# A change to a kernel

A Trainium2 kernel in raw Bass. Each change is traced through the code before it is run; then its result is given, and at the end why.

## The inputs

From the reference program:

~~~python
kernel_name = 'mk_adj_preln_d1_adj_r2_6c73da'
_drawn_inputs = setup_inputs
def setup_inputs(seed: int=0):
    np.random.seed(seed)
    _w = jnp.asarray
    def _rec_inputs():
        import jax
        import jax.numpy as jnp
        _gk = jax.random.key(seed)
        x = -0.0005207 + 1.001 * jax.random.normal(jax.random.fold_in(_gk, 1), (16, 512, 128), jnp.float32)
        _a = jax.random.bernoulli(jax.random.fold_in(_gk, 2), 0.03125, (16, 512, 512))
        _a = jnp.logical_or(_a, jnp.swapaxes(_a, -1, -2))
        _a = jnp.logical_or(_a, jnp.eye(512, dtype=bool))
        _af = _a.astype(jnp.float32)
        _af = _af * jax.random.uniform(jax.random.fold_in(_gk, 3), (16, 512, 512), jnp.float32, 0.05, 1)
        adj = _af
        return (x, adj)
    x, adj = _rec_inputs()
    def _L0_gnn_setup():
        import jax, jax.numpy as jnp
        import numpy as np
        B, N, F = (8, 512, 128)
        OUT, REL = (128, 16)
        NADJ = 7
        key = jax.random.key(seed)
        k0, k1, k2, k3, k4 = jax.random.split(key, 5)
        features = jax.random.normal(k0, (B, N, F), dtype=jnp.float32)
        A1 = jax.random.uniform(k1, (B, N, N), dtype=jnp.float32)
        A2 = jax.random.uniform(k2, (B, N, N), dtype=jnp.float32)
        W = jax.random.normal(k3, (NADJ, F + REL, OUT), dtype=jnp.float32) * 0.05
        W_edges = jnp.ones((NADJ, REL), dtype=jnp.float32)
        b = jax.random.uniform(k4, (N, OUT), dtype=jnp.float32, minval=-0.05, maxval=0.05)
        return {'features': features, 'A1': A1, 'A2': A2, 'W': W, 'W_edges': W_edges, 'b': b}
    _L0_gnn_all = _L0_gnn_setup()
    _L0_gnn_in = {k: v for k, v in _L0_gnn_all.items() if k in ('W', 'W_edges', 'b')}
    del _L0_gnn_all
    return {'x': x, 'adj': adj, 'L0_gnn_W': _L0_gnn_in['W'], 'L0_gnn_W_edges': _L0_gnn_in['W_edges'], 'L0_gnn_b': _L0_gnn_in['b']}
def setup_inputs(seed=0):
    import zlib
    import numpy as np
    out = dict(_drawn_inputs(seed))
    spreads = {'L0_gnn_W_edges': (1.0, 0.2)}
    factors = {'L0_gnn_b': 8.0}
    for name, (base, spread) in spreads.items():
        noise = np.random.default_rng([zlib.crc32(name.encode()), seed]).standard_normal(out[name].shape)
        drawn = base * np.exp(spread * noise) if base else spread * noise
        out[name] = jnp.asarray(drawn.astype(out[name].dtype))
    for name, factor in factors.items():
        out[name] = (out[name] * factor).astype(out[name].dtype)
    return out
~~~

## The kernel

This version passes the check below. Parts that the changes do not touch are left out, as marked.

~~~python
from contextlib import ExitStack
import concourse.bass as bass
from concourse import mybir
def gnn_layer(nc, x, adj, W, W_edges, bias, out):
    fp32 = mybir.dt.float32
    fp32r = mybir.dt.float32r
    ALU = mybir.AluOpType
    ACT = mybir.ActivationFunctionType
    B, N, F = x.shape
    R, FE, O = W.shape
    REL = FE - F
    P = 128
    C = N // P
    EPS = 1e-5
    W_DVE = R // 2
# ... lines 16 to 22 stand in the diff
    with ctx:
        def sb(name, shape, dt=fp32):
            return ctx.enter_context(nc.sbuf_tensor(name, shape, dt))
        def bank(name):
            return ctx.enter_context(nc.psum_tensor(name, [P, N], fp32))
        def sem(name):
            return ctx.enter_context(nc.semaphore(name))
        def pair(make, name, *args):
            return [make(f"{name}{q}", *args) for q in range(2)]
        ident = sb("ident", [P, P])
        minus_half, eps, minus_one = (sb(s, [P, C]) for s in ("minus_half", "eps", "minus_one"))
        w_sb = sb("w_sb", [P, R, O])
        w_hi = sb("w_hi", [P, R, O], fp32r)
        w_lo = sb("w_lo", [P, R, O], fp32r)
        we_sb = sb("we_sb", [R * REL, O])
        wedge = sb("wedge", [R * REL, 1])
        own_relation = sb("own_relation", [R * REL, R])
        wedge_cols = sb("wedge_cols", [R * REL, R])
        c_col = sb("c_col", [P, R])
        bias_sb = sb("bias_sb", [P, C, O])
        warm = sb("warm", [P, N], fp32r)
# ... lines 44 to 50 left out
        h_sb = pair(sb, "h_sb", [P, C, F])
        h_hi = pair(sb, "h_hi", [P, C, F], fp32r)
        h_lo = pair(sb, "h_lo", [P, C, F], fp32r)
        ht_hi = pair(sb, "ht_hi", [P, N], fp32r)
        ht_lo = pair(sb, "ht_lo", [P, N], fp32r)
        stats = pair(sb, "stats", [P, C, 6])
        mean_var = pair(sb, "mean_var", [P, C, 2])
        var_eps = pair(sb, "var_eps", [P, C])
# ... lines 59 to 68 stand in the diff
        bwd_lo = sb("bwd_lo", [P, N], fp32r)
# ... lines 70 to 82 stand in the diff
            sem(s) for s in ("w_loaded", "we_loaded", "wedge_loaded", "bias_loaded"))
# ... lines 84 to 91 stand in the diff
        h0_ready, h0_hi_ready, h0_lo_ready = sem("h0_ready"), sem("h0_hi_ready"), sem("h0_lo_ready")
        c_multiplied, c_ready = sem("c_multiplied"), sem("c_ready")
        w_hi_ready, w_lo_ready = sem("w_hi_ready"), sem("w_lo_ready")
        bn_done, mean_var_ready, ve_ready, rstd_ready, shift_ready = (
            sem(s) for s in ("bn_done", "mean_var_ready", "ve_ready", "rstd_ready", "shift_ready"))
        h_ready, h_hi_ready, h_lo_ready = sem("h_ready"), sem("h_hi_ready"), sem("h_lo_ready")
        h_turned, ht_hi_ready, ht_lo_ready = sem("h_turned"), sem("ht_hi_ready"), sem("ht_lo_ready")
        a_hi_ready = [sem(f"a_hi_ready{j}") for j in range(C)]
        a_lo_ready = [sem(f"a_lo_ready{j}") for j in range(C)]
# ... lines 101 to 106 stand in the diff
        filled = {r: sem(f"filled{r}") for r in (*FWD, *BWD)}
        rel_done = [sem(f"rel_done{r}") for r in range(R)]
        joined = [sem(f"joined{r}") for r in range(R)]
        best_turned, out_ready = sem("best_turned"), sem("out_ready")
        half_filled, half_done, half_joined, half_turned, half_out_ready = (
            sem(s) for s in ("half_filled", "half_done", "half_joined", "half_turned", "half_out_ready"))
        def wait(eng, semaphore, count):
            if not isinstance(count, int) or count > 0:
                eng.wait_ge(semaphore, count)
        def after(k, q):
# ... lines 117 to 124 stand in the diff
                step(k, 0, 2)
                step(k, 1, 2)
            step(PAIRS - 1, 0, 1)
            step(PAIRS - 1, 1, 0)
        block = ctx.enter_context(nc.Block())
        @block.sync
        def _(sp):
# ... lines 132 to 135 left out
            def reload_x(k, q):
                b = 2 * k + q
                sp.wait_ge(h_ready, b + 1)
                sp.wait_ge(xb_ready, b + 1)
                load_x(k + 1, q)
            def reload_a(k, q):
                b = 2 * k + q
                sp.wait_ge(a_turned[C - 1], b + 1)
# ... lines 144 to 180 stand in the diff
            load_x(0, 1)
            sp.dma_start(we_sb[:], W[:, F:FE, :]).then_inc(we_loaded, 16)
            with nc.allow_non_contiguous_dma(reason="a few hundred bytes, once"):
                sp.dma_start(wedge[:], W_edges.rearrange("r (d one) -> (r d) one", one=1)).then_inc(wedge_loaded, 16)
            for j in range(C):
# ... lines 186 to 205 stand in the diff
                sp.dma_start(out[B - 1, half * HALF:(half + 1) * HALF, :].rearrange("(j p) o -> p j o", p=P),
                             o_sb[1][:, half * C // 2:(half + 1) * C // 2, :]).then_inc(out_stored[1], 16)
            sp.wait_ge(out_stored[0], 16 * PAIRS)
            sp.wait_ge(out_stored[1], 16 * (PAIRS + 1))
        @block.gpsimd
        def _(pool):
            def reciprocal_std(k, q):
                b = 2 * k + q
                pool.wait_ge(mean_var_ready, b + 1)
                wait(pool, h_ready, b - 1)
                pool.tensor_tensor(var_eps[q][:], mean_var[q][:, :, 1], eps[:], ALU.add)
                pool.tensor_tensor(neg_mean[q][:], mean_var[q][:, :, 0], minus_one[:], ALU.mult).then_inc(ve_ready, 1)
                pool.wait_ge(ve_ready, b + 1)
                pool.tensor_tensor(rstd[q][:], var_eps[q][:], minus_half[:], ALU.pow).then_inc(rstd_ready, 1)
                pool.wait_ge(rstd_ready, b + 1)
                pool.tensor_tensor(shift[q][:], neg_mean[q][:], rstd[q][:], ALU.mult).then_inc(shift_ready, 1)
            def split_a(k, q, j):
                b = 2 * k + q
                pool.wait_ge(a_hi_ready[j], b + 1)
                wait(pool, bwd_done, b - 1)
                pool.tensor_tensor(a_lo[q][:, j, :], a_sb[q][:, j, :], a_hi[q][:, j, :].bitcast(fp32),
                                   ALU.subtract).then_inc(a_lo_ready[j], 1)
            def split_h(k, q):
                b = 2 * k + q
                pool.wait_ge(h_hi_ready, b + 1)
                wait(pool, fwd_done, b - 1)
                wait(pool, bwd_done, b - 1)
                pool.tensor_tensor(h_lo[q][:], h_sb[q][:], h_hi[q][:].bitcast(fp32),
                                   ALU.subtract).then_inc(h_lo_ready, 1)
            def add_bias(k, q):
                b = 2 * k + q
                pool.wait_ge(x_loaded[q], 16 * (k + 1))
                wait(pool, out_ready, b - 1)
                pool.tensor_tensor(xb_sb[q][:], x_sb[q][:], bias_sb[:], ALU.add).then_inc(xb_ready, 1)
            def first_step():
                ahead = (0, 1)
# ... lines 242 to 268 stand in the diff
            pool.memset(minus_one[:], -1.0).then_inc(consts_ready, 1)
            pool.wait_ge(ident_zeroed, 1)
            pool.affine_select(out=ident[:], in_=ident[:], compare_op=ALU.not_equal, fill=1.0, base=0,
# ... lines 272 to 275 left out
            for j in range(1, C):
                chunk, last = h_sb[0][:, j, :], j == C - 1
                pool.wait_ge(h_hi_ready if last else h0_hi_ready, 1 if last else j + 1)
                pool.tensor_tensor(h_lo[0][:, j, :], chunk, h_hi[0][:, j, :].bitcast(fp32),
                                   ALU.subtract).then_inc(h_lo_ready if last else h0_lo_ready, 1)
            first_step()
            later_batches(pool, step)
        @block.scalar
        def _(act):
            def round_a(k, q, j):
# ... lines 286 to 301 stand in the diff
                act.wait_ge(shift_ready, b + 1)
                wait(act, h_lo_ready, b - 1)
                wait(act, h_turned, b - 1)
                for j in range(C):
                    last = act.activation(h_sb[q][:, j, :], x_sb[q][:, j, :], ACT.Relu,
                                          bias=shift[q][:, j:j + 1], scale=rstd[q][:, j:j + 1])
                last.then_inc(h_ready, 1)
            def round_ht(k, q):
# ... lines 310 to 316 stand in the diff
                wait(act, rel_done[FWD[-1]], b)
                act.activation(fwd_hi[:], fwd_ps[:], ACT.Copy).then_inc(fwd_hi_ready, 1)
            def round_bwd(k, q):
                b = 2 * k + q
# ... lines 321 to 338 stand in the diff
                act.wait_ge(w_loaded, 16)
# ... lines 340 to 384 stand in the diff
                               scale=rstd[0][:, j:j + 1]).then_inc(h_ready if j == C - 1 else h0_ready, 1)
            for j in range(C - 1):
                round_a(0, 0, j)
# ... lines 388 to 391 left out
            round_a(0, 0, C - 1)
            for i in range(C):
                round_at(0, 0, i)
            round_ht(0, 0)
# ... lines 396 to 411 stand in the diff
                dve.wait_ge(x_loaded[q], 16 * (k + 1))
                for j in range(C):
                    last = dve.bn_stats(stats[q][:, j, :], x_sb[q][:, j, :])
                last.then_inc(bn_done, 1)
            def mean_and_variance(q):
                for j in range(C):
                    last = dve.bn_aggr(mean_var[q][:, j, :], stats[q][:, j, :])
# ... lines 419 to 425 left out
            def split_at(k, q, i):
                b = 2 * k + q
                dve.wait_ge(at_hi_ready[i], b + 1)
                wait(dve, fwd_done, b - 1)
                dve.tensor_tensor(at_lo[q][:, i, :], at_bank(b, i)[:], at_hi[q][:, i, :].bitcast(fp32),
                                  ALU.subtract).then_inc(at_lo_ready[i], 1)
            def split_ht(k, q):
# ... lines 433 to 439 stand in the diff
                dve.tensor_tensor(fwd_lo[:], fwd_ps[:], fwd_hi[:].bitcast(fp32),
                                  ALU.subtract).then_inc(fwd_lo_ready, 1)
            def split_bwd(k, q):
                dve.wait_ge(bwd_hi_ready, 2 * k + q + 1)
                dve.tensor_tensor(bwd_lo[:], bwd_ps[:], bwd_hi[:].bitcast(fp32),
# ... lines 445 to 451 stand in the diff
                    dve.scalar_tensor_tensor(out=best[q][:], in0=held[:], scalar=c_col[:, r:r + 1],
                                             in1=best[q][:], op0=ALU.add, op1=ALU.max).then_inc(joined[r], 1)
                else:
                    dve.tensor_tensor(best[q][:], held[:], best[q][:], ALU.max).then_inc(joined[r], 1)
            def finish(k, q):
                b = 2 * k + q
# ... lines 458 to 464 stand in the diff
                dve.wait_ge(w_hi_ready, 1)
                dve.tensor_tensor(w_lo[:, :W_DVE, :], w_sb[:, :W_DVE, :], w_hi[:, :W_DVE, :].bitcast(fp32),
                                  ALU.subtract).then_inc(w_lo_ready, 1)
# ... lines 468 to 518 stand in the diff
                              mybir.AxisListType.X, ALU.add).then_inc(own_relation_ready, 1)
            moments(0, 0)
            dve.wait_ge(bn_done, 1)
# ... lines 522 to 525 left out
            def split_a(j):
                dve.wait_ge(a_hi_ready[j], 1)
                dve.tensor_tensor(a_lo[0][:, j, :], a_sb[0][:, j, :], a_hi[0][:, j, :].bitcast(fp32),
                                  ALU.subtract).then_inc(a_lo_ready[j], 1)
            def round_h_chunk(j):
                last = j == C - 1
# ... lines 532 to 548 left out
            dve.tensor_tensor(wedge_cols[:], wedge[:].to_broadcast([R * REL, R]), own_relation[:],
                              ALU.mult).then_inc(wedge_cols_ready, 1)
# ... lines 551 to 580 stand in the diff
            def turn_a(k, q, i):
# ... lines 582 to 585 left out
                if i >= 2:
                    pe.wait_ge(at_lo_ready[i - 2], b + 1)
                else:
                    pe.wait_ge(at_lo_ready[i + 2], b)
                for j in range(C):
                    last = pe.transpose(at_bank(b, i)[:, j * P:(j + 1) * P], a_sb[q][:, j, i * P:(i + 1) * P], ident[:])
                last.then_inc(a_turned[i], 1)
# ... lines 593 to 608 stand in the diff
                pe.matmul(out, w_hi_, m_lo, start=False, stop=False, skip_group_check=onto)
                return pe.matmul(out, w_lo_, m_hi, start=False, stop=stop, skip_group_check=onto)
            def bwd(k, q, j):
                b = 2 * k + q
                if isinstance(b, int) and b == 0 and j < C - 1:
# ... lines 614 to 622 left out
                last = passes(bwd_ps[:], h_hi[q][:, j, :], h_lo[q][:, j, :], a_hi[q][:, j, :], a_lo[q][:, j, :],
# ... lines 624 to 626 left out
            def fwd(k, q, i):
                b = 2 * k + q
                if i == 0:
                    pe.wait_ge(h_hi_ready, b + 1)
                    pe.wait_ge(h_lo_ready, b + 1)
                    wait(pe, fwd_lo_ready, b)
                pe.wait_ge(at_hi_ready[i], b + 1)
                pe.wait_ge(at_lo_ready[i], b + 1)
                last = passes(fwd_ps[:], h_hi[q][:, i, :], h_lo[q][:, i, :], at_hi[q][:, i, :], at_lo[q][:, i, :],
                              i == 0, i == C - 1)
                if i == C - 1:
                    last.then_inc(fwd_done, 1)
            def eye(k, q, r):
                b = 2 * k + q
# ... lines 641 to 656 stand in the diff
                    pe.wait_ge(fwd_hi_ready, b + 1)
                    pe.wait_ge(fwd_lo_ready, b + 1)
                else:
                    hi, lo = bwd_hi, bwd_lo
                    pe.wait_ge(bwd_hi_ready, b + 1)
                    pe.wait_ge(bwd_lo_ready, b + 1)
                passes(to[:], w_hi[:, r, :], w_lo[:, r, :], hi[:], lo[:], False, True, onto=True).then_inc(rel_done[r], 1)
            def first_step():
                ahead = (0, 1)
# ... lines 666 to 727 stand in the diff
                for i in range(C):
                    last = pe.transpose(at_bank(0, i)[:, j * P:(j + 1) * P], a_sb[0][:, j, i * P:(i + 1) * P], ident[:])
                    if j == C - 1:
                        last.then_inc(a_turned[i], 1)
# ... lines 732 to 752 stand in the diff
    import numpy as np
# ... lines 754 to 758 left out
    for name in _INS:
        a = np.ascontiguousarray(inputs[name])
        arrays[f"in_{name}"] = a
        args.append(nc.dram_tensor(f"in_{name}", a.shape, mybir.dt.from_np(a.dtype), kind="ExternalInput").ap())
# ... lines 763 to 766 left out
~~~

## The check

Each version is built for the chip and then run in the instruction-level simulator with its race detector on. The run must end, and the outputs must be finite and agree with the reference within bounds. A version can fail by a data race, a semaphore race, a deadlock, NaN or inf, wrong values, a read of memory that it has not written, or a refusal by the build. The simulator fills memory that was never written with NaN and refuses most reads of bytes that still belong to an earlier tile.

## Change 1, to the kernel above

~~~diff
--- before.py
+++ after.py
@@ -16,7 +16,9 @@
     WARM = 8
     FWD, BWD, EYE = (0, 1), (3, 4), (2, 5, 6)
     ORDER = (*EYE, *FWD, *BWD)
-    OTHER = {EYE[0]: 0, EYE[1]: 1, EYE[2]: 0, FWD[0]: 1, FWD[1]: 0, BWD[0]: 1, BWD[1]: 0}
+    BANK = {EYE[0]: 0, EYE[1]: 1, FWD[0]: 2, FWD[1]: 0, BWD[0]: 2, BWD[1]: 0, EYE[2]: 1}
+    SUMS_BANK = 1
+    S = 2 * C
     PAIRS = B // 2
     HALF = N // 2
     ctx = ExitStack()
@@ -59,10 +61,9 @@
         neg_mean = pair(sb, "neg_mean", [P, C])
         rstd = pair(sb, "rstd", [P, C])
         shift = pair(sb, "shift", [P, C])
-        fsum = pair(sb, "fsum", [P, C])
-        bsum = pair(sb, "bsum", [P, C])
-        fsum_all = pair(sb, "fsum_all", [P, N])
-        bsum_all = pair(sb, "bsum_all", [P, N])
+        sums = pair(sb, "sums", [P, 2, C])
+        sum_rows = pair(sb, "sum_rows", [S, P])
+        sum_all = pair(sb, "sum_all", [P, 2, N])
         fwd_hi = sb("fwd_hi", [P, N], fp32r)
         fwd_lo = sb("fwd_lo", [P, N], fp32r)
         bwd_hi = sb("bwd_hi", [P, N], fp32r)
@@ -70,13 +71,11 @@
         best = pair(sb, "best", [P, N])
         o_sb = pair(sb, "o_sb", [P, C, O])
         at_ps = pair(bank, "at_ps")
-        ht_ps = bank("ht_ps")
-        best_ps = bank("best_ps")
+        turn_ps = bank("turn_ps")
         fwd_ps = bank("fwd_ps")
         bwd_ps = bank("bwd_ps")
-        rel_ps = pair(bank, "rel_ps")
-        fsum_dram = [nc.dram_tensor(f"fsum_dram{q}", [C, P], fp32, kind="Internal").ap() for q in range(2)]
-        bsum_dram = [nc.dram_tensor(f"bsum_dram{q}", [C, P], fp32, kind="Internal").ap() for q in range(2)]
+        rel_ps = [bank(f"rel_ps{i}") for i in range(3)]
+        sums_dram = [nc.dram_tensor(f"sums_dram{q}", [S, P], fp32, kind="Internal").ap() for q in range(2)]
         def at_bank(b, i):
             return rel_ps[i] if isinstance(b, int) and b == 0 and i < 2 else at_ps[i % 2]
         w_loaded, we_loaded, wedge_loaded, bias_loaded = (
@@ -84,8 +83,7 @@
         a_loaded = [[sem(f"a_loaded{q}_{j}") for j in range(C)] for q in range(2)]
         x_loaded = pair(sem, "x_loaded")
         out_stored = pair(sem, "out_stored")
-        fsum_stored, fsum_spread = pair(sem, "fsum_stored"), pair(sem, "fsum_spread")
-        bsum_stored, bsum_spread = pair(sem, "bsum_stored"), pair(sem, "bsum_spread")
+        sums_stored, sums_spread = pair(sem, "sums_stored"), pair(sem, "sums_spread")
         ident_zeroed, ident_ready, consts_ready = sem("ident_zeroed"), sem("ident_ready"), sem("consts_ready")
         warm_zeroed = sem("warm_zeroed")
         own_relation_ready, wedge_cols_ready = sem("own_relation_ready"), sem("wedge_cols_ready")
@@ -101,6 +99,7 @@
         a_turned = [sem(f"a_turned{i}") for i in range(C)]
         at_hi_ready = [sem(f"at_hi_ready{i}") for i in range(C)]
         at_lo_ready = [sem(f"at_lo_ready{i}") for i in range(C)]
+        sums_turned, sum_rows_ready = sem("sums_turned"), sem("sum_rows_ready")
         xb_ready = sem("xb_ready")
         fwd_done, fwd_hi_ready, fwd_lo_ready = sem("fwd_done"), sem("fwd_hi_ready"), sem("fwd_lo_ready")
         bwd_done, bwd_hi_ready, bwd_lo_ready = sem("bwd_done"), sem("bwd_hi_ready"), sem("bwd_lo_ready")
@@ -117,8 +116,8 @@
             return (k, 1) if q == 0 else (k + 1, 0)
         def before(k, q):
             return (k, 0) if q == 1 else (k - 1, 1)
-        def rel_bank(q, r):
-            return rel_ps[(q + OTHER[r]) % 2]
+        def rel_bank(b, r):
+            return rel_ps[2] if isinstance(b, int) and b == 0 and r == EYE[2] else rel_ps[BANK[r]]
         def later_batches(eng, step):
             step(0, 1, 2)
             with eng.Fori(1, PAIRS - 1) as k:
@@ -144,37 +143,24 @@
                 for j in range(C):
                     sp.wait_ge(a_lo_ready[j], b + 1)
                     load_a(k + 1, q, j)
-            def store_fsum(k, q):
-                sp.wait_ge(a_hi_ready[C - 1], 2 * k + q + 1)
-                with nc.allow_non_contiguous_dma(reason="a word a row, 2 KB"):
-                    sp.dma_start(fsum_dram[q].rearrange("j p -> p j"), fsum[q][:]).then_inc(fsum_stored[q], 16)
-            def spread_fsum(k, q):
-                sp.wait_ge(fsum_stored[q], 16 * (k + 1))
-                sp.dma_start(fsum_all[q][:], fsum_dram[q].rearrange("j p -> (j p)").unsqueeze(0).to_broadcast([P, N])
-                             ).then_inc(fsum_spread[q], 16)
-            def store_bsum(k, q):
-                sp.wait_ge(at_hi_ready[C - 1], 2 * k + q + 1)
-                with nc.allow_non_contiguous_dma(reason="a word a row, 2 KB"):
-                    sp.dma_start(bsum_dram[q].rearrange("j p -> p j"), bsum[q][:]).then_inc(bsum_stored[q], 16)
-            def spread_bsum(k, q):
-                sp.wait_ge(bsum_stored[q], 16 * (k + 1))
-                sp.dma_start(bsum_all[q][:], bsum_dram[q].rearrange("j p -> (j p)").unsqueeze(0).to_broadcast([P, N])
-                             ).then_inc(bsum_spread[q], 16)
+            def spread_sums(k, q):
+                b = 2 * k + q
+                sp.wait_ge(sum_rows_ready, b + 1)
+                sp.dma_start(sums_dram[q][:, :], sum_rows[q][:]).then_inc(sums_stored[q], 16)
+                sp.wait_ge(sums_stored[q], 16 * (k + 1))
+                sp.dma_start(sum_all[q][:].rearrange("p t n -> p (t n)"),
+                             sums_dram[q].rearrange("s p -> (s p)").unsqueeze(0).to_broadcast([P, 2 * N])
+                             ).then_inc(sums_spread[q], 16)
             def store(k, q):
                 sp.wait_ge(out_ready, 2 * k + q + 1)
                 sp.dma_start(out[2 * k + q, :, :].rearrange("(j p) o -> p j o", p=P), o_sb[q][:]).then_inc(out_stored[q], 16)
             def step(k, q, more, stored=True):
-                ahead = after(k, q)
                 if stored:
-                    store(*before(k, q))
-                store_fsum(*ahead)
-                spread_fsum(*ahead)
+                    store(k - 1, q)
                 if more:
-                    reload_x(*ahead)
-                store_bsum(*ahead)
-                if more:
-                    reload_a(*ahead)
-                spread_bsum(*ahead)
+                    reload_x(k, q)
+                    reload_a(k, q)
+                spread_sums(k, q)
             load_x(0, 0)
             for j in range(C):
                 load_a(0, 0, j)
@@ -186,20 +172,13 @@
                 load_a(0, 1, j)
             sp.dma_start(w_sb[:], W[:, 0:F, :].rearrange("r f o -> f r o")).then_inc(w_loaded, 16)
             sp.dma_start(bias_sb[:], bias.rearrange("(j p) o -> p j o", p=P)).then_inc(bias_loaded, 16)
-            store_fsum(0, 0)
-            store_bsum(0, 0)
-            spread_fsum(0, 0)
-            spread_bsum(0, 0)
-            reload_x(0, 0)
-            reload_a(0, 0)
             step(0, 0, True, stored=False)
-            step(0, 1, True)
-            with sp.Fori(1, PAIRS - 2) as k:
+            step(0, 1, True, stored=False)
+            with sp.Fori(1, PAIRS - 1) as k:
                 step(k, 0, True)
                 step(k, 1, True)
-            step(PAIRS - 2, 0, True)
-            step(PAIRS - 2, 1, False)
             step(PAIRS - 1, 0, False)
+            step(PAIRS - 1, 1, False)
             store(PAIRS - 1, 0)
             for half, (ready, count) in enumerate(((half_out_ready, 1), (out_ready, B))):
                 sp.wait_ge(ready, count)
@@ -242,27 +221,23 @@
                 pool.wait_ge(w_hi_ready, 1)
                 pool.tensor_tensor(w_lo[:, W_DVE:, :], w_sb[:, W_DVE:, :], w_hi[:, W_DVE:, :].bitcast(fp32),
                                    ALU.subtract).then_inc(w_lo_ready, 1)
+                reciprocal_std(*ahead)
                 pool.wait_ge(bias_loaded, 16)
                 add_bias(0, 0)
-                reciprocal_std(*ahead)
+                split_h(*ahead)
                 split_a(*ahead, 0)
                 split_a(*ahead, 1)
-                split_h(*ahead)
-                split_a(*ahead, 2)
-                split_a(*ahead, 3)
-                reciprocal_std(1, 0)
-                add_bias(*ahead)
             def step(k, q, left):
                 if left:
+                    reciprocal_std(*after(k, q))
+                add_bias(k, q)
+                split_a(k, q, 2)
+                split_a(k, q, 3)
+                if left:
                     ahead = after(k, q)
+                    split_h(*ahead)
                     split_a(*ahead, 0)
                     split_a(*ahead, 1)
-                    split_h(*ahead)
-                    if left > 1:
-                        reciprocal_std(k + 1, q)
-                    split_a(*ahead, 2)
-                    split_a(*ahead, 3)
-                    add_bias(*ahead)
             pool.memset(ident[:], 0.0).then_inc(ident_zeroed, 1)
             pool.memset(minus_half[:], -0.5)
             pool.memset(eps[:], EPS)
@@ -286,16 +261,16 @@
                 b = 2 * k + q
                 act.wait_ge(a_loaded[q][j], 16 * (k + 1))
                 wait(act, bwd_done, b - 1)
-                wait(act, fsum_stored[q], 16 * k)
+                wait(act, sums_turned, b - 1)
                 act.activation(a_hi[q][:, j, :], a_sb[q][:, j, :], ACT.Copy,
-                               accum_out=fsum[q][:, j:j + 1]).then_inc(a_hi_ready[j], 1)
+                               accum_out=sums[q][:, 0, j:j + 1]).then_inc(a_hi_ready[j], 1)
             def round_at(k, q, i):
                 b = 2 * k + q
                 act.wait_ge(a_turned[i], b + 1)
                 wait(act, fwd_done, b - 1)
-                wait(act, bsum_stored[q], 16 * k)
+                wait(act, sums_turned, b - 1)
                 act.activation(at_hi[q][:, i, :], at_bank(b, i)[:], ACT.Copy,
-                               accum_out=bsum[q][:, i:i + 1]).then_inc(at_hi_ready[i], 1)
+                               accum_out=sums[q][:, 1, i:i + 1]).then_inc(at_hi_ready[i], 1)
             def normalise(k, q):
                 b = 2 * k + q
                 act.wait_ge(x_loaded[q], 16 * (k + 1))
@@ -310,7 +285,7 @@
                 b = 2 * k + q
                 act.wait_ge(h_turned, b + 1)
                 wait(act, rel_done[EYE[-1]], b - 1)
-                act.activation(ht_hi[q][:], ht_ps[:], ACT.Copy).then_inc(ht_hi_ready, 1)
+                act.activation(ht_hi[q][:], turn_ps[:], ACT.Copy).then_inc(ht_hi_ready, 1)
             def round_fwd(k, q):
                 b = 2 * k + q
                 act.wait_ge(fwd_done, b + 1)
@@ -321,18 +296,20 @@
                 act.wait_ge(bwd_done, b + 1)
                 wait(act, rel_done[BWD[-1]], b)
                 act.activation(bwd_hi[:], bwd_ps[:], ACT.Copy).then_inc(bwd_hi_ready, 1)
-            def fill(k, q, r, earlier):
-                b = 2 * k + q
-                spread, rows = (fsum_spread, fsum_all) if r in FWD else (bsum_spread, bsum_all)
-                act.wait_ge(spread[q], 16 * (k + 1))
-                act.wait_ge(joined[earlier], b + 1)
-                act.activation(rel_bank(q, r)[:], rows[q][:], ACT.Copy, scale=c_col[:, r:r + 1]).then_inc(filled[r], 1)
+            def take_sums(k, q, turned_ps=rel_ps[SUMS_BANK]):
+                act.wait_ge(sums_turned, 2 * k + q + 1)
+                wait(act, sums_stored[q], 16 * k)
+                act.activation(sum_rows[q][:], turned_ps[0:S, 0:P], ACT.Copy).then_inc(sum_rows_ready, 1)
+            def fill(k, q, r, to, after_it, cols=slice(0, N)):
+                act.wait_ge(sums_spread[q], 16 * (k + 1))
+                act.activation(to[:, cols], sum_all[q][:, 0 if r in FWD else 1, cols], ACT.Copy,
+                               scale=c_col[:, r:r + 1]).then_inc(after_it, 1)
             def join_first(k, q):
                 b = 2 * k + q
                 r = ORDER[0]
                 act.wait_ge(rel_done[r], b + 1)
                 wait(act, best_turned, b - 1)
-                act.activation(best[q][:], rel_bank(q, r)[:], ACT.Identity,
+                act.activation(best[q][:], rel_bank(b, r)[:], ACT.Identity,
                                bias=c_col[:, r:r + 1]).then_inc(joined[r], 1)
             def first_step():
                 ahead = (0, 1)
@@ -340,45 +317,51 @@
                 act.activation(w_hi[:], w_sb[:], ACT.Copy).then_inc(w_hi_ready, 1)
                 round_bwd(0, 0)
                 round_a(*ahead, 0)
-                round_a(*ahead, 1)
                 round_at(*ahead, 0)
                 round_at(*ahead, 1)
                 normalise(*ahead)
+                take_sums(0, 0)
                 act.wait_ge(c_ready, 1)
                 join_first(0, 0)
                 round_fwd(0, 0)
+                round_a(*ahead, 1)
+                round_ht(*ahead)
                 round_a(*ahead, 2)
-                fill(0, 0, FWD[0], EYE[1])
-                round_at(*ahead, 2)
-                fill(0, 0, FWD[1], EYE[2])
-                round_at(*ahead, 3)
-                round_ht(*ahead)
                 round_a(*ahead, 3)
-                fill(0, 0, BWD[0], FWD[0])
             def step(k, q, left):
+                b = 2 * k + q
                 prev = before(k, q)
-                fill(*prev, BWD[1], FWD[1])
+                round_at(k, q, 2)
+                round_at(k, q, 3)
+                if not left:
+                    take_sums(k, q, at_ps[0])
+                join_first(k, q)
+                if isinstance(b, int) and b == 1:
+                    act.wait_ge(joined[EYE[2]], b)
+                else:
+                    act.wait_ge(joined[BWD[0]], b - 1)
+                fill(*prev, FWD[0], rel_ps[BANK[FWD[0]]], filled[FWD[0]])
+                act.wait_ge(joined[EYE[0]], b + 1)
+                fill(*prev, FWD[1], rel_ps[BANK[FWD[1]]], filled[FWD[1]])
                 if left:
                     ahead = after(k, q)
                     normalise(*ahead)
-                    round_a(*ahead, 0)
-                    round_a(*ahead, 1)
-                join_first(k, q)
-                round_fwd(k, q)
+                act.wait_ge(joined[FWD[0]], b)
+                fill(*prev, BWD[0], rel_ps[BANK[BWD[0]]], filled[BWD[0]])
                 if left:
                     round_at(*ahead, 0)
-                fill(k, q, FWD[0], EYE[1])
+                    take_sums(k, q)
+                act.wait_ge(joined[FWD[1]], b)
+                fill(*prev, BWD[1], rel_ps[BANK[BWD[1]]], filled[BWD[1]])
                 if left:
                     round_at(*ahead, 1)
                     round_ht(*ahead)
-                fill(k, q, FWD[1], EYE[2])
-                if left:
-                    round_a(*ahead, 2)
-                    round_a(*ahead, 3)
-                    fill(k, q, BWD[0], FWD[0])
+                    round_fwd(k, q)
+                    for j in range(C):
+                        round_a(*ahead, j)
                     round_bwd(k, q)
-                    round_at(*ahead, 2)
-                    round_at(*ahead, 3)
+                else:
+                    round_fwd(k, q)
             act.wait_ge(ident_ready, 1)
             def normalise_chunk(j):
                 act.activation(h_sb[0][:, j, :], x_sb[0][:, j, :], ACT.Relu, bias=shift[0][:, j:j + 1],
@@ -396,16 +379,17 @@
             first_step()
             later_batches(act, step)
             k, q = PAIRS - 1, 1
-            r0, r1 = BWD
-            act.wait_ge(bsum_spread[q], 16 * (k + 1))
+            act.wait_ge(joined[BWD[0]], B - 1)
+            fill(k, q, FWD[0], rel_ps[BANK[FWD[0]]], filled[FWD[0]])
+            act.wait_ge(joined[BWD[1]], B - 1)
+            fill(k, q, FWD[1], rel_ps[BANK[FWD[1]]], filled[FWD[1]])
+            round_bwd(k, q)
             act.wait_ge(fwd_lo_ready, B)
-            act.activation(fwd_ps[:], bsum_all[q][:], ACT.Copy, scale=c_col[:, r0:r0 + 1]).then_inc(filled[r0], 1)
-            round_bwd(k, q)
-            for half, (earlier, after_it) in enumerate(((FWD[0], half_filled), (FWD[1], filled[r1]))):
-                cols = slice(half * HALF, (half + 1) * HALF)
-                act.wait_ge(joined[earlier], B)
-                act.activation(rel_bank(q, earlier)[:, cols], bsum_all[q][:, cols], ACT.Copy,
-                               scale=c_col[:, r1:r1 + 1]).then_inc(after_it, 1)
+            fill(k, q, BWD[0], fwd_ps, filled[BWD[0]])
+            act.wait_ge(joined[EYE[2]], B)
+            fill(k, q, BWD[1], rel_ps[BANK[EYE[2]]], half_filled, slice(0, HALF))
+            act.wait_ge(bwd_lo_ready, B)
+            fill(k, q, BWD[1], bwd_ps, filled[BWD[1]], slice(HALF, N))
         @block.vector
         def _(dve):
             def moments(k, q):
@@ -433,7 +417,7 @@
                 b = 2 * k + q
                 dve.wait_ge(ht_hi_ready, b + 1)
                 wait(dve, rel_done[EYE[-1]], b - 1)
-                dve.tensor_tensor(ht_lo[q][:], ht_ps[:], ht_hi[q][:].bitcast(fp32),
+                dve.tensor_tensor(ht_lo[q][:], turn_ps[:], ht_hi[q][:].bitcast(fp32),
                                   ALU.subtract).then_inc(ht_lo_ready, 1)
             def split_fwd(k, q):
                 dve.wait_ge(fwd_hi_ready, 2 * k + q + 1)
@@ -445,7 +429,7 @@
                                   ALU.subtract).then_inc(bwd_lo_ready, 1)
             def join(k, q, r, held=None):
                 b = 2 * k + q
-                held = rel_bank(q, r) if held is None else held
+                held = rel_bank(b, r) if held is None else held
                 dve.wait_ge(rel_done[r], b + 1)
                 dve.wait_ge(joined[ORDER[ORDER.index(r) - 1]], b + 1)
                 if r in EYE:
@@ -458,7 +442,7 @@
                 dve.wait_ge(best_turned, b + 1)
                 dve.wait_ge(xb_ready, b + 1)
                 wait(dve, out_stored[q], 16 * k)
-                dve.tensor_tensor(o_sb[q][:].rearrange("p j o -> p (j o)"), best_ps[:],
+                dve.tensor_tensor(o_sb[q][:].rearrange("p j o -> p (j o)"), turn_ps[:],
                                   xb_sb[q][:].rearrange("p j o -> p (j o)"), ALU.add).then_inc(out_ready, 1)
             def first_step():
                 ahead = (0, 1)
@@ -468,51 +452,46 @@
                 moments(*ahead)
                 dve.wait_ge(bn_done, 2)
                 mean_and_variance(1)
-                split_bwd(0, 0)
                 split_at(*ahead, 0)
                 split_at(*ahead, 1)
                 round_h(*ahead)
                 join(0, 0, EYE[1])
+                split_ht(*ahead)
+                join(0, 0, EYE[2])
                 split_fwd(0, 0)
-                join(0, 0, EYE[2])
-                split_at(*ahead, 2)
                 moments(1, 0)
                 dve.wait_ge(bn_done, 3)
                 mean_and_variance(0)
-                join(0, 0, FWD[0])
-                split_at(*ahead, 3)
-                split_ht(*ahead)
-                join(0, 0, FWD[1])
             def step(k, q, left):
+                b = 2 * k + q
                 prev = before(k, q)
-                join(*prev, BWD[0])
-                join(*prev, BWD[1])
+                if not (isinstance(b, int) and b == 1):
+                    finish(k - 1, q)
+                split_at(k, q, 2)
+                split_at(k, q, 3)
+                split_bwd(*prev)
+                join(k, q, EYE[1])
+                join(*prev, FWD[0])
                 if left:
                     ahead = after(k, q)
                     round_h(*ahead)
-                    if left > 1:
-                        moments(k + 1, q)
-                        dve.wait_ge(bn_done, 2 * k + q + 3)
-                split_fwd(k, q)
+                join(*prev, FWD[1])
+                if left:
+                    split_at(*ahead, 0)
+                if left > 1:
+                    moments(k + 1, q)
+                join(*prev, BWD[0])
+                if left > 1:
+                    dve.wait_ge(bn_done, b + 3)
+                if left:
+                    split_at(*ahead, 1)
                 if left > 1:
                     mean_and_variance(q)
-                join(k, q, EYE[1])
-                if left:
-                    split_at(*ahead, 0)
+                join(*prev, BWD[1])
+                if left:
+                    split_ht(*ahead)
                 join(k, q, EYE[2])
-                if left:
-                    split_at(*ahead, 1)
-                    split_ht(*ahead)
-                finish(*prev)
-                join(k, q, FWD[0])
-                if left:
-                    join(k, q, FWD[1])
-                    split_bwd(k, q)
-                    split_at(*ahead, 2)
-                    split_at(*ahead, 3)
-                else:
-                    split_bwd(k, q)
-                    join(k, q, FWD[1])
+                split_fwd(k, q)
             dve.memset(warm[:].bitcast(fp32), 0.0).then_inc(warm_zeroed, 1)
             dve.wait_ge(ident_ready, 1)
             dve.tensor_reduce(own_relation[:], ident[0:R * REL, 0:R * REL].rearrange("p (r d) -> p r d", d=REL),
@@ -551,30 +530,32 @@
             split_a(3)
             split_at(0, 0, 0)
             split_at(0, 0, 1)
-            dve.wait_ge(c_multiplied, 1)
-            dve.tensor_copy(c_col[:], best_ps[:, 0:R]).then_inc(c_ready, 1)
             split_at(0, 0, 2)
             split_at(0, 0, 3)
             split_ht(0, 0)
+            dve.wait_ge(c_multiplied, 1)
+            dve.tensor_copy(c_col[:], rel_ps[0][:, 0:R]).then_inc(c_ready, 1)
             first_step()
             later_batches(dve, step)
             k, q = PAIRS - 1, 1
-            r0, r1 = BWD
-            join(k, q, r0, fwd_ps)
-            dve.wait_ge(joined[r0], B)
-            for half, (held, done, count, after_it) in enumerate(((FWD[0], half_done, 1, half_joined),
-                                                                  (FWD[1], rel_done[r1], B, joined[r1]))):
+            finish(k, 0)
+            split_bwd(k, q)
+            join(k, q, FWD[0])
+            join(k, q, FWD[1])
+            join(k, q, BWD[0], fwd_ps)
+            dve.wait_ge(joined[BWD[0]], B)
+            for half, (held, done, count, after_it) in enumerate(((rel_ps[BANK[EYE[2]]], half_done, 1, half_joined),
+                                                                  (bwd_ps, rel_done[BWD[1]], B, joined[BWD[1]]))):
                 cols = slice(half * HALF, (half + 1) * HALF)
                 dve.wait_ge(done, count)
-                dve.tensor_tensor(best[q][:, cols], rel_bank(q, held)[:, cols], best[q][:, cols],
-                                  ALU.max).then_inc(after_it, 1)
+                dve.tensor_tensor(best[q][:, cols], held[:, cols], best[q][:, cols], ALU.max).then_inc(after_it, 1)
             dve.wait_ge(xb_ready, B)
             dve.wait_ge(out_stored[1], 16 * (PAIRS - 1))
-            for half, (turned_ps, turned, count, after_it) in enumerate(((ht_ps, half_turned, 1, half_out_ready),
-                                                                         (best_ps, best_turned, B, out_ready))):
+            for half, (turned, count, after_it) in enumerate(((half_turned, 1, half_out_ready),
+                                                              (best_turned, B, out_ready))):
                 cols = slice(half * HALF, (half + 1) * HALF)
                 dve.wait_ge(turned, count)
-                dve.tensor_tensor(o_sb[1][:].rearrange("p j o -> p (j o)")[:, cols], turned_ps[:, cols],
+                dve.tensor_tensor(o_sb[1][:].rearrange("p j o -> p (j o)")[:, cols], at_ps[half][:, cols],
                                   xb_sb[1][:].rearrange("p j o -> p (j o)")[:, cols], ALU.add).then_inc(after_it, 1)
         @block.tensor
         def _(pe):
@@ -593,16 +574,25 @@
             def turn_h(k, q):
                 b = 2 * k + q
                 pe.wait_ge(h_ready, b + 1)
-                wait(pe, ht_lo_ready, b)
+                if isinstance(b, int) and b == 1:
+                    pe.wait_ge(ht_lo_ready, 1)
+                else:
+                    wait(pe, out_ready, b - 2)
+                    wait(pe, ht_lo_ready, b)
                 for j in range(C):
-                    last = pe.transpose(ht_ps[:, j * P:(j + 1) * P], h_sb[q][:, j, :], ident[:])
+                    last = pe.transpose(turn_ps[:, j * P:(j + 1) * P], h_sb[q][:, j, :], ident[:])
                 last.then_inc(h_turned, 1)
-            def turn_best(k, q):
+            def turn_sums(k, q, to=rel_ps[SUMS_BANK]):
+                b = 2 * k + q
+                pe.wait_ge(a_hi_ready[C - 1], b + 1)
+                pe.wait_ge(at_hi_ready[C - 1], b + 1)
+                pe.transpose(to[0:S, 0:P], sums[q][:].rearrange("p t c -> p (t c)"), ident[:]).then_inc(sums_turned, 1)
+            def turn_best(k, q, ht_count):
                 b = 2 * k + q
                 pe.wait_ge(joined[ORDER[-1]], b + 1)
-                wait(pe, out_ready, b)
+                pe.wait_ge(ht_lo_ready, ht_count)
                 for j in range(C):
-                    last = pe.transpose(best_ps[:, j * P:(j + 1) * P], best[q][:, j * P:(j + 1) * P], ident[:])
+                    last = pe.transpose(turn_ps[:, j * P:(j + 1) * P], best[q][:, j * P:(j + 1) * P], ident[:])
                 last.then_inc(best_turned, 1)
             def passes(out, w_hi_, w_lo_, m_hi, m_lo, start, stop, onto=False):
                 pe.matmul(out, w_hi_, m_hi, start=start, stop=False, skip_group_check=onto)
@@ -641,16 +631,17 @@
                 if r == EYE[0]:
                     pe.wait_ge(ht_hi_ready, b + 1)
                     pe.wait_ge(ht_lo_ready, b + 1)
-                    wait(pe, joined[BWD[0]], b)
+                    wait(pe, joined[BWD[1]], b - 1)
                 elif r == EYE[1]:
-                    wait(pe, joined[BWD[1]], b)
-                else:
-                    pe.wait_ge(joined[EYE[0]], b + 1)
-                passes(rel_bank(q, r)[:], w_hi[:, r, :], w_lo[:, r, :], ht_hi[q][:], ht_lo[q][:],
+                    wait(pe, joined[EYE[2]], b)
+                elif not (isinstance(b, int) and b == 0):
+                    pe.wait_ge(joined[EYE[1]], b + 1)
+                    pe.wait_ge(sum_rows_ready, b + 1)
+                passes(rel_bank(b, r)[:], w_hi[:, r, :], w_lo[:, r, :], ht_hi[q][:], ht_lo[q][:],
                        True, True).then_inc(rel_done[r], 1)
             def along(k, q, r, to=None):
                 b = 2 * k + q
-                to = rel_bank(q, r) if to is None else to
+                to = rel_ps[BANK[r]] if to is None else to
                 pe.wait_ge(filled[r], b + 1)
                 if r in FWD:
                     hi, lo = fwd_hi, fwd_lo
@@ -666,62 +657,59 @@
                 for j in range(C):
                     bwd(0, 0, j)
                 turn_h(0, 0)
+                fwd(0, 0, 0)
+                fwd(0, 0, 1)
                 pe.wait_ge(we_loaded, 16)
                 pe.wait_ge(wedge_cols_ready, 1)
-                pe.matmul(best_ps[:, 0:R], we_sb[:], wedge_cols[:], start=True, stop=True).then_inc(c_multiplied, 1)
-                fwd(0, 0, 0)
-                fwd(0, 0, 1)
+                pe.matmul(rel_ps[0][:, 0:R], we_sb[:], wedge_cols[:], start=True, stop=True).then_inc(c_multiplied, 1)
+                turn_sums(0, 0)
+                fwd(0, 0, 2)
                 turn_a(*ahead, 0)
+                fwd(0, 0, 3)
                 turn_a(*ahead, 1)
-                fwd(0, 0, 2)
-                fwd(0, 0, 3)
                 pe.wait_ge(w_hi_ready, 1)
                 pe.wait_ge(w_lo_ready, 2)
-                pe.wait_ge(at_lo_ready[1], 1)
+                pe.wait_ge(c_ready, 1)
                 eye(0, 0, EYE[0])
+                eye(0, 0, EYE[2])
+                pe.wait_ge(sum_rows_ready, 1)
                 eye(0, 0, EYE[1])
-                eye(0, 0, EYE[2])
+                turn_h(*ahead)
                 turn_a(*ahead, 2)
-                along(0, 0, FWD[0])
                 turn_a(*ahead, 3)
-                turn_h(*ahead)
-                along(0, 0, FWD[1])
             def step(k, q, left):
+                b = 2 * k + q
                 ahead, prev = after(k, q), before(k, q)
                 fwd(k, q, 0)
-                along(*prev, BWD[0])
+                eye(k, q, EYE[0])
                 fwd(k, q, 1)
-                along(*prev, BWD[1])
+                if not left:
+                    turn_sums(k, q, at_ps[0])
+                eye(k, q, EYE[1])
                 fwd(k, q, 2)
-                eye(k, q, EYE[0])
+                along(*prev, FWD[0])
                 fwd(k, q, 3)
-                eye(k, q, EYE[1])
+                along(*prev, FWD[1])
                 if left:
                     turn_a(*ahead, 0)
                     turn_a(*ahead, 1)
                     turn_h(*ahead)
-                turn_best(*prev)
-                if left:
-                    eye(k, q, EYE[2])
-                    bwd(k, q, 0)
-                    bwd(k, q, 1)
-                    along(k, q, FWD[0])
-                    bwd(k, q, 2)
-                    along(k, q, FWD[1])
-                    bwd(k, q, 3)
+                    pe.wait_ge(joined[EYE[1]], b + 1)
+                    turn_sums(k, q)
+                bwd(k, q, 0)
+                along(*prev, BWD[0])
+                bwd(k, q, 1)
+                along(*prev, BWD[1])
+                bwd(k, q, 2)
+                eye(k, q, EYE[2])
+                bwd(k, q, 3)
+                if left:
                     turn_a(*ahead, 2)
                     turn_a(*ahead, 3)
-                else:
-                    bwd(k, q, 0)
-                    eye(k, q, EYE[2])
-                    bwd(k, q, 1)
-                    along(k, q, FWD[0])
-                    bwd(k, q, 2)
-                    bwd(k, q, 3)
-                    along(k, q, FWD[1])
+                turn_best(*prev, b + 2 if left else B)
             pe.wait_ge(warm_zeroed, 1)
             for _ in range(WARM):
-                pe.matmul(bwd_ps[:], warm[:, 0:P], warm[:], start=True, stop=True)
+                pe.matmul(rel_ps[2][:], warm[:, 0:P], warm[:], start=True, stop=True)
             pe.wait_ge(ident_ready, 1)
             for j in range(C):
                 pe.wait_ge(a_loaded[0][j], 16)
@@ -732,21 +720,23 @@
             first_step()
             later_batches(pe, step)
             k, q = PAIRS - 1, 1
-            r0, r1 = BWD
-            along(k, q, r0, fwd_ps)
-            for half, (held, ready, count, done) in enumerate(((FWD[0], half_filled, 1, half_done),
-                                                               (FWD[1], filled[r1], B, rel_done[r1]))):
+            along(k, q, FWD[0])
+            along(k, q, FWD[1])
+            along(k, q, BWD[0], fwd_ps)
+            r = BWD[1]
+            for half, (to, ready, count, done) in enumerate(((rel_ps[BANK[EYE[2]]], half_filled, 1, half_done),
+                                                             (bwd_ps, filled[r], B, rel_done[r]))):
                 cols = slice(half * HALF, (half + 1) * HALF)
                 pe.wait_ge(ready, count)
-                passes(rel_bank(q, held)[:, cols], w_hi[:, r1, :], w_lo[:, r1, :], bwd_hi[:, cols], bwd_lo[:, cols],
+                passes(to[:, cols], w_hi[:, r, :], w_lo[:, r, :], bwd_hi[:, cols], bwd_lo[:, cols],
                        False, True, onto=True).then_inc(done, 1)
-            pe.wait_ge(ht_lo_ready, B)
-            pe.wait_ge(out_ready, B - 1)
-            for half, (turned_ps, ready, count, after_it) in enumerate(((ht_ps, half_joined, 1, half_turned),
-                                                                        (best_ps, joined[r1], B, best_turned))):
+            pe.wait_ge(at_lo_ready[3], B)
+            pe.wait_ge(sum_rows_ready, B)
+            for half, (ready, count, after_it) in enumerate(((half_joined, 1, half_turned),
+                                                             (joined[r], B, best_turned))):
                 pe.wait_ge(ready, count)
                 for j in range(half * C // 2, (half + 1) * C // 2):
-                    last = pe.transpose(turned_ps[:, j * P:(j + 1) * P], best[q][:, j * P:(j + 1) * P], ident[:])
+                    last = pe.transpose(at_ps[half][:, j * P:(j + 1) * P], best[q][:, j * P:(j + 1) * P], ident[:])
                 last.then_inc(after_it, 1)
 _INS = ["x", "adj", "L0_gnn_W", "L0_gnn_W_edges", "L0_gnn_b"]
 def kernel(**inputs):
~~~

### Trace

1. The diff, in order.
- Constants: `BANK`, `SUMS_BANK = 1`, `S = 8`; `OTHER` is gone.
- SBUF: `sums`, `sum_rows`, `sum_all` replace the fsum/bsum buffers.
- PSUM: `turn_ps` replaces `ht_ps` and `best_ps`; `rel_ps` has three banks.
- DRAM and semaphores: `sums_dram`, `sums_stored`, `sums_spread`, `sums_turned`, `sum_rows_ready`.
- `rel_bank` takes b, with relation 6 of batch 0 in bank 2.
- SP: `spread_sums`; `step` handles its own batch.
- Pool: reordered.
- ACT: `take_sums`, new `fill`, reordered step and tail.
- DVE: reordered; `c_col` comes from `rel_ps[0]`; new tail.
- PE: `turn_sums`, shared `turn_ps`, reordered step; tail uses `fwd_ps`, `rel_ps[1]`, `bwd_ps` and `at_ps`.

2. Space and shapes. PSUM: at 2 + turn 1 + fwd 1 + bwd 1 + rel 3 = 8 banks, exactly the eight available. SBUF per partition: `sum_all` is 2 × 4096 B, replacing four 2048 B rows; the rest is about 1 KiB more. `sums` viewed as [128, 8] transposes to [8, 128], matching `to[0:S, 0:P]`. The DRAM row order is t, c, p, so the flat result is t·512 + c·128 + p, as `sum_all` expects.

3. First batch, bank 0. The c matmul writes `rel_ps[0]`, which held transposed chunk 0. `fwd(0,0,0)` before it waits `at_lo_ready[0]>=1`, after the ACT read as well. EYE[0] then waits `c_ready`. Bank 1: `fwd(0,0,1)` waits `at_lo_ready[1]` before `turn_sums(0,0)`, and EYE[1] waits `sum_rows_ready>=1`. Bank 2: only warm matmuls precede relation 6, on the same engine.

4. Does batch 1's EYE[0] overwrite bank 0 while ACT still reads batch 0's? `wait(pe, joined[BWD[1]], 0)` does nothing. But `pe.wait_ge(ht_lo_ready, 2)` needs DVE's `split_ht(0,1)`, issued after `join(0,0,EYE[1])` waited `joined[2]>=1`. Ordered transitively.

5. Middle trip, k=3, q=0, b=6. Bank 0: EYE[0] waits `joined[4]>=5`, batch 4's last read. FWD[1] of batch 5 is filled after `joined[2]>=7`; BWD[1] after `joined[1]>=6`. Bank 2: FWD[0] is filled after `joined[3]>=5`; BWD[0] after `joined[0]>=6`. Bank 1: EYE[1] waits `joined[6]>=6`; `turn_sums` follows `joined[5]>=7`; EYE[2] waits `sum_rows_ready>=7`. Every reuse has its reader's count. At b=1 the special wait `joined[EYE[2]]>=1` covers bank 2.

6. Accumulation bits. `along` matmuls have no start. Bank 2's bits were set over 512 columns by `start=True` matmuls; banks 0 and 1 get a full `start=True` eye before any fill lands there. The Trainium skill's PSUM page says ACT and DVE writes leave those bits alone, so the filled values are accumulated onto. The tail's `fwd_ps` and `bwd_ps` likewise have bits set by their own groups.

7. `turn_ps`. At b=6, `turn_h` of batch 7 waits `out_ready>=5`, i.e. finish of batch 4, and `ht_lo_ready>=7`. `turn_best` of batch 5 waits `ht_lo_ready>=8`. In step 15, `turn_best` of batch 14 waits `joined[4]>=15`; DVE issues that join after `finish` of batch 13. VectorE is strict FIFO, so this too is closed.

8. Sum buffers. `round_a` and `round_at` for b wait `sums_turned>=b-1`, the transpose of b-2. `take_sums` waits `sums_stored[q]>=16k`. A new `sum_all` broadcast follows `sum_rows_ready>=b+1`, and ACT issued b-2's fills before that. Each fill had waited for the preceding `sums_spread`, so the DRAM row was read already.

9. Cycles? At b=6 ACT's `round_at(ahead,0)` needs PE's `turn_a(ahead,0)`, after `along(prev,FWD[1])`, whose fill ACT already issued. `take_sums` needs `turn_h(ahead)`, fed by the earlier `normalise`, and DVE's EYE[1] join, also earlier. `moments(k+1,q)` needs `xb_ready>=7`: Pool's `add_bias` waits `out_ready>=5`, which DVE's `finish` supplies at the head of its step. SP's spread of batch 6 feeds fills only in step 7. No cycle shows.

10. Last trip, `step(7, 1, 0)`, b=15. The sums transpose now goes elsewhere: `if not left: turn_sums(k, q, at_ps[0])`, placed after `fwd(k,q,1)` and before `fwd(k,q,2)`. What does `at_ps[0]` hold? In step 14 PE ran `turn_a(*ahead, 2)`, writing batch 15's chunk 2 to `at_bank(15,2) = at_ps[0]`. Its readers are ACT `round_at(7,1,2)` and DVE `split_at(7,1,2)`.

11. Is the DVE read finished before the transpose? `turn_sums` waits `a_hi_ready[3]>=16` and `at_hi_ready[3]>=16`. Both are ACT increments; the latter covers ACT's read of chunk 2, since ScalarE is strict FIFO. DVE's read completes with `at_lo_ready[2]` reaching 16. Before `turn_sums`, PE has waited only `at_lo_ready[0]>=16` and `at_lo_ready[1]>=16`; `at_lo_ready[2]>=16` is first waited in `fwd(k,q,2)`, after it.

12. Could another wait imply it? `round_at(7,1,3)` waits `a_turned[3]>=16`, `fwd_done>=14`, `sums_turned>=14`; none needs `split_at(7,1,2)`. `eye(7,1,EYE[0])` waits `ht_lo_ready>=16` and `joined[4]>=14`; `fwd(7,1,0)` waits `fwd_lo_ready>=15`. Those DVE increments all come from step 14 or earlier, while `split_at(k,q,2)` is in step 15, behind `finish(k-1,q)`. ACT's chunk-3 rounding and DVE's chunk-2 subtraction can run side by side. So PE's write to `at_ps[0][0:8, 0:128]` is unordered with DVE's read of the whole bank: same bytes, same bank and quadrant. The PSUM page calls such a pairing a collision, and the overwritten words would enter `at_lo`.

13. Remaining tail. The last transposes wait `at_lo_ready[3]>=16` and `sum_rows_ready>=16`, and `fwd(7,1,2)` has covered chunk 2 by then. Fills to `fwd_ps` and `bwd_ps` wait `fwd_lo_ready` and `bwd_lo_ready` at 16; the half in bank 1 waits `joined[6]>=16`. No second fault there.

14. Weighing: no build refusal, cycle or uninitialised read appeared. The one fault is the last batch's sums transpose into `at_ps[0]` without any ordering after `split_at` of chunk 2. The race detector should report it in step 15; wrong values are only a possible consequence.

Verdict before the run: it fails with a data race (chance of passing: 7 in 100).

### Result

The version failed with a data race.

~~~text
PsumBankConflict: PSUM bank conflict (core 0): PE WRITE(at_ps0) and the earlier DVE READ(at_ps0) both use PSUM bank 0, partitions 0-31, and nothing orders them: the earlier instruction is DVE instruction #367 and engine PE is only synchronized with DVE instructions through #365.
Prior Instruction I-1147 : DVE TensorTensor wait:S[fwd_done]>=14 out=[dt.float32r@at_lo1_set+1024:[[2048, 128], [1, 512]]] in=[dt.float32@at_ps0_set:[[512, 128], [1, 512]], dt.float32@at_hi1_set+1024:[[2048, 128], [1, 512]]] op=AluOpType.subtract  update:S[at_lo_ready2]++1
Current Instruction I-1897 :  PE Matmult wait:S[at_hi_ready3]>=16 out=[dt.float32@at_ps0_set:[[512, 8], [1, 128]]] in=[dt.float32@ident_set:[[128, 128], [1, 128]], dt.float32@sums1_set:[[8, 128], [1, 8]]] start_tensor_calc=True stop_tensor_calc=True is_transpose=True tile_size=(128, 32) tile_position=(0, 0)  update:S[sums_turned]++1
~~~

## Trying a fix

Steps 10 to 12 found this fault. I-1147, DVE instruction #367, is `split_at(7, 1, 2)` reading `at_ps0`; I-1897 is the last batch's `turn_sums`, holding `S[at_hi_ready3]>=16`. PE has seen DVE only through #365. A repair must supply `at_lo_ready[2]>=16` before that transpose.

~~~diff
--- before.py
+++ after.py
@@ -685,4 +685,5 @@
                 fwd(k, q, 1)
                 if not left:
+                    pe.wait_ge(at_lo_ready[2], b + 1)
                     turn_sums(k, q, at_ps[0])
                 eye(k, q, EYE[1])
~~~

The wait puts DVE's whole read of `at_ps[0]` before the transpose. It cannot close a cycle: `split_at(7, 1, 2)` needs batch 13's `finish`, served by step 14's `turn_best`, and ACT's `round_at(7, 1, 2)`, issued before `take_sums`. Count 16 is that semaphore's last. The tail's `at_ps` transposes already wait for their readers. The remaining risk is a fault that the stop hid in the tail or in the numbers. Chance of passing: 89 in 100.

The patched version passed the check.

The run confirms that ordering the transpose after DVE's read removes the reported race, and that no cycle or second fault in the tail stops the program; the patched version was not run on a chip. The patch cures the fault with the one missing edge. It gives up the overlap of DVE's chunk 2 subtraction with the last batch's sums transpose and `eye(k, q, EYE[1])`; `fwd(k, q, 2)` behind them waited for that subtraction already. The try's statement that a repair must supply `at_lo_ready[2]>=16` is too strict: by the printed code `at_lo_ready[3]>=16` would also do, since DVE runs `split_at(k, q, 3)` after the chunk 2 read and ACT rounds chunk 3 before `take_sums`.

## Why change 1 failed

The rule is that two engines using one PSUM bank and quadrant must be ordered, reads included; the check enforces it and the Trainium skill's PSUM page states it. Before the change no sums transpose existed: the sums went from SBUF through DRAM, so nothing wrote this bank between `turn_a` and its readers.

A chip has the same missing order: if DVE lags, the transpose overwrites words still to be subtracted, or overlaps the read.

The trace in hindsight. The forecast was right, and by the real cause. Steps 10 to 12 decided it, and they hold. Step 12's claim that PE's other DVE waits reach no further than step 14 fits the gap between the message's two DVE instruction numbers. The patched version's passing run supports steps 9 and 13, which found no cycle and no second fault in the tail.

To carry over. When a change sends a result to a different PSUM bank, list every other engine that still reads or writes that bank in the same quadrants and find, before the new write, a wait on that engine's own semaphore or on something ordered after that access; a count raised by one reader does not by itself cover another.
